# A change to a kernel

A Trainium2 kernel in Tile. Each change is traced through the code before it is run; then its result is given, and at the end why.

## The reference

~~~python
import numpy as np
import jax
import jax.numpy as jnp
def _softmax(x, axis=-1):
    return jax.nn.softmax(x, axis=axis)
def _gelu(x):
    return jax.nn.gelu(x, approximate=True)
def _silu(x):
    return jax.nn.silu(x)
def _sigmoid(x):
    return jax.nn.sigmoid(x)
def _layernorm(x, axis=-1, eps=1e-05):
    m = jnp.mean(x, axis=axis, keepdims=True)
    v = jnp.var(x, axis=axis, keepdims=True)
    return (x - m) / jnp.sqrt(v + eps)
def _scatter_add(tgt, idx, src, axis=0):
    return tgt.at[idx].add(src)
def _segment_sum(src, seg, n):
    return jax.ops.segment_sum(src, seg, n)
kernel_name = 'mk_seq_preln_d1_jaxref_r4_f49497'
def setup_inputs(seed: int=0):
    np.random.seed(seed)
    _w = jnp.asarray
    def _L0_attn_setup():
        import jax, jax.numpy as jnp
        import numpy as np
        D_MODEL = 512
        GN_EPS = 1e-05
        key = jax.random.key(seed)
        ks = jax.random.split(key, 6)
        B, T, D = (4, 512, D_MODEL)
        s = 1.0 / np.sqrt(D)
        return {'x': jax.random.normal(ks[0], (B, T, D), dtype=jnp.float32), 'Wr': jax.random.normal(ks[1], (D, D), dtype=jnp.float32) * s, 'Wk': jax.random.normal(ks[2], (D, D), dtype=jnp.float32) * s, 'Wv': jax.random.normal(ks[3], (D, D), dtype=jnp.float32) * s, 'Wo': jax.random.normal(ks[4], (D, D), dtype=jnp.float32) * s, 'decay': jnp.ones((D,), dtype=jnp.float32) * 0.99, 'gn_weight': jnp.ones((D,), dtype=jnp.float32), 'gn_bias': jnp.zeros((D,), dtype=jnp.float32)}
    _L0_attn_in = _L0_attn_setup()
    def _L0_ffn_setup():
        import jax, jax.numpy as jnp
        import numpy as np
        E = 64
        K = 4
        H = 512
        I = 384
        C = 64
        B, S = (1, 512)
        key = jax.random.key(seed)
        ks = jax.random.split(key, 8)
        sh = 1.0 / np.sqrt(H).astype(np.float32)
        si = 1.0 / np.sqrt(I).astype(np.float32)
        return {'x': jax.random.normal(ks[0], (B, S, H), jnp.float32), 'w_router': jax.random.normal(ks[1], (E, H), jnp.float32) * sh, 'w_gate': jax.random.normal(ks[2], (E, H, I), jnp.float32) * sh, 'w_up': jax.random.normal(ks[3], (E, H, I), jnp.float32) * sh, 'w_down': jax.random.normal(ks[4], (E, I, H), jnp.float32) * si, 'w_sh_gate': jax.random.normal(ks[5], (H, I), jnp.float32) * sh, 'w_sh_up': jax.random.normal(ks[6], (H, I), jnp.float32) * sh, 'w_sh_down': jax.random.normal(ks[7], (I, H), jnp.float32) * si}
    _L0_ffn_in = _L0_ffn_setup()
    _d = {'L0_attn_x': _L0_attn_in['x'], 'L0_attn_Wr': _L0_attn_in['Wr'], 'L0_attn_Wk': _L0_attn_in['Wk'], 'L0_attn_Wv': _L0_attn_in['Wv'], 'L0_attn_Wo': _L0_attn_in['Wo'], 'L0_attn_decay': _L0_attn_in['decay'], 'L0_attn_gn_weight': _L0_attn_in['gn_weight'], 'L0_attn_gn_bias': _L0_attn_in['gn_bias'], 'L0_ffn_w_router': _L0_ffn_in['w_router'], 'L0_ffn_w_gate': _L0_ffn_in['w_gate'], 'L0_ffn_w_up': _L0_ffn_in['w_up'], 'L0_ffn_w_down': _L0_ffn_in['w_down'], 'L0_ffn_w_sh_gate': _L0_ffn_in['w_sh_gate'], 'L0_ffn_w_sh_up': _L0_ffn_in['w_sh_up'], 'L0_ffn_w_sh_down': _L0_ffn_in['w_sh_down']}
    _x0 = _d['L0_attn_x']
    _d['L0_attn_x'] = jax.random.normal(jax.random.fold_in(jax.random.key(seed), 1), (2, 1024, 512), dtype=_x0.dtype)
    del _x0
    return _d
def reference(L0_attn_x, L0_attn_Wr, L0_attn_Wk, L0_attn_Wv, L0_attn_Wo, L0_attn_decay, L0_attn_gn_weight, L0_attn_gn_bias, L0_ffn_w_router, L0_ffn_w_gate, L0_ffn_w_up, L0_ffn_w_down, L0_ffn_w_sh_gate, L0_ffn_w_sh_up, L0_ffn_w_sh_down):
    def _L0_attn_ref(x, Wr, Wk, Wv, Wo, decay, gn_weight, gn_bias):
        import jax, jax.numpy as jnp
        import numpy as np
        D_MODEL = 512
        GN_EPS = 1e-05
        B, T, D = x.shape
        r = jax.nn.sigmoid(jnp.einsum('btd,ed->bte', x, Wr))
        k = jnp.einsum('btd,ed->bte', x, Wk)
        v = jnp.einsum('btd,ed->bte', x, Wv)
        d = jax.nn.sigmoid(decay)
        log_decay = jnp.log(jnp.clip(d, 1e-07, None))
        pos = jnp.arange(T, dtype=x.dtype)
        scale = jnp.exp(pos[:, None] * log_decay[None, :])
        scaled = k * v / jnp.clip(scale, 1e-10, None)[None]
        state = jnp.cumsum(scaled, axis=1) * scale[None]
        out = r * state
        mean = jnp.mean(out, axis=(1, 2), keepdims=True)
        var = jnp.mean(jnp.square(out - mean), axis=(1, 2), keepdims=True)
        normed = (out - mean) * jax.lax.rsqrt(var + GN_EPS)
        normed = normed * gn_weight + gn_bias
        return jnp.einsum('btd,ed->bte', normed, Wo)
    def _L0_ffn_ref(x, w_router, w_gate, w_up, w_down, w_sh_gate, w_sh_up, w_sh_down):
        import jax, jax.numpy as jnp
        import numpy as np
        E = 64
        K = 4
        H = 512
        I = 384
        C = 64
        B, S = (1, 512)
        b, s, h = x.shape
        xf = x.reshape(-1, h)
        T = xf.shape[0]
        P = T * K
        logits = xf @ w_router.T
        top_vals, top_idx = jax.lax.top_k(logits, K)
        w_tok = jax.nn.softmax(top_vals.astype(jnp.float32), axis=-1)
        e_flat = top_idx.reshape(-1)
        tok_flat = jnp.repeat(jnp.arange(T), K)
        w_flat = w_tok.reshape(-1)
        order = jnp.argsort(e_flat)
        tok_s = tok_flat[order]
        w_s = w_flat[order]
        counts = jnp.zeros((E,), jnp.int32).at[e_flat].add(1)
        offsets = jnp.cumsum(counts) - counts
        pos = offsets[:, None] + jnp.arange(C)[None, :]
        valid = jnp.arange(C)[None, :] < counts[:, None]
        pos_c = jnp.clip(pos, 0, P - 1)
        tok_ec = tok_s[pos_c]
        w_ec = jnp.where(valid, w_s[pos_c], 0.0)
        x_ec = xf[tok_ec]
        g = jax.nn.silu(jnp.einsum('ech,ehi->eci', x_ec, w_gate))
        u = jnp.einsum('ech,ehi->eci', x_ec, w_up)
        y = jnp.einsum('eci,eih->ech', g * u, w_down)
        contrib = (y * w_ec[..., None]).reshape(-1, h)
        combined = jnp.zeros_like(xf).at[tok_ec.reshape(-1)].add(contrib)
        sg = jax.nn.silu(xf @ w_sh_gate)
        su = xf @ w_sh_up
        combined = combined + sg * su @ w_sh_down
        return combined.reshape(b, s, h)
    x = L0_attn_x
    x = x + _L0_attn_ref(_layernorm(x, axis=-1), L0_attn_Wr, L0_attn_Wk, L0_attn_Wv, L0_attn_Wo, L0_attn_decay, L0_attn_gn_weight, L0_attn_gn_bias)
    x = x + _L0_ffn_ref(_layernorm(x, axis=-1), L0_ffn_w_router, L0_ffn_w_gate, L0_ffn_w_up, L0_ffn_w_down, L0_ffn_w_sh_gate, L0_ffn_w_sh_up, L0_ffn_w_sh_down)
    return x
_drawn_inputs = setup_inputs
def setup_inputs(seed=0):
    import zlib
    import numpy as np
    out = dict(_drawn_inputs(seed))
    spreads = {'L0_attn_decay': (0.9900000095367432, 0.2),
     'L0_attn_gn_weight': (1.0, 0.2),
     'L0_attn_gn_bias': (0.0, 0.1)}
    factors = {}
    for name, (base, spread) in spreads.items():
        noise = np.random.default_rng([zlib.crc32(name.encode()), seed]).standard_normal(out[name].shape)
        drawn = base * np.exp(spread * noise) if base else spread * noise
        out[name] = jnp.asarray(drawn.astype(out[name].dtype))
    for name, factor in factors.items():
        out[name] = (out[name] * factor).astype(out[name].dtype)
    return out
~~~

## The kernel

This version passes the check below.

~~~python
import math
from contextlib import ExitStack
import concourse.bass as bass
import concourse.tile as tile
from concourse import mybir
from concourse.masks import make_identity, make_upper_triangular
from concourse._compat import with_exitstack
F32 = mybir.dt.float32
F32R = mybir.dt.float32r
BF16 = mybir.dt.bfloat16
I32 = mybir.dt.int32
U32 = mybir.dt.uint32
AF = mybir.ActivationFunctionType
ALU = mybir.AluOpType
AX = mybir.AxisListType
PSUM = bass.MemoryType.PSUM
DRAM = bass.MemoryType.DRAM
LN_EPS = 1e-5
GN_EPS = 1e-5
SCALE_MIN = 1e-10
DECAY_MIN = 1e-7
LN2_HI = 0.693359375
LN2_LO = math.log(2.0) - LN2_HI
EXP_TERMS = 10
P = 128
B, T = 2, 1024
N, D, E, I = B * T, 512, 64, 384
K = 4
C = 64
KC = D // P
IC = I // P
G = 512
NT = N // P
NG = N // G
TG = G // P
GB = T // G
TB = T // P
SPARE = C
NW = KC * P
@with_exitstack
def preln_decay_attn_moe_kernel(
    ctx: ExitStack,
    tc: tile.TileContext,
    x: bass.AP,
    w_kvr: bass.AP,
    woT: bass.AP,
    decay: bass.AP,
    gn_w: bass.AP,
    gn_b: bass.AP,
    w_routerT: bass.AP,
    w_gate: bass.AP,
    w_up: bass.AP,
    w_down: bass.AP,
    w_sh_gate: bass.AP,
    w_sh_up: bass.AP,
    w_sh_down: bass.AP,
    out: bass.AP,
):
    nc = tc.nc
    const = ctx.enter_context(tc.tile_pool(name="const", bufs=1))
    small = ctx.enter_context(tc.tile_pool(name="small", bufs=3))
    dram = ctx.enter_context(tc.tile_pool(name="dram", bufs=1, space=DRAM))
    ps_tr = ctx.enter_context(tc.tile_pool(name="ps_tr", bufs=2, space=PSUM))
    ps_mm = ctx.enter_context(tc.tile_pool(name="ps_mm", bufs=5, space=PSUM))
    ps_tab = ctx.enter_context(tc.tile_pool(name="ps_tab", bufs=1, space=PSUM))
    acc = dram.tile([N + SPARE, D], F32, name="acc")
    xn_d = dram.tile([N + SPARE, D], F32, name="xn_d")
    def mm_tile(name):
        return ps_mm.tile([P, 512], F32, tag="mm", name=name)
    def tr_tile(name):
        return ps_tr.tile([P, 4, P], F32, tag="tr", name=name)
    ident = const.tile([P, P], F32, name="ident")
    make_identity(nc, ident)
    eps = const.tile([P, 1], F32, name="eps")
    nc.vector.memset(eps, LN_EPS)
    neg_half = const.tile([P, 1], F32, name="neg_half")
    nc.vector.memset(neg_half, -0.5)
    before = const.tile([P, P], BF16, name="before")
    ones_bf = const.tile([P, P], BF16, name="ones_bf")
    mean_mat = const.tile([P, P], F32, name="mean_mat")
    iota_e = const.tile([P, E], F32, name="iota_e")
    iota_c = const.tile([P, 2, C], F32, name="iota_c")
    tok_1 = const.tile([P, NT], F32, name="tok_1")
    spare_1 = const.tile([P, 1], F32, name="spare_1")
    w_rt = const.tile([P, KC, E], F32, name="w_rt")
    zero = const.tile([P, 1], F32, name="zero")
    nc.vector.memset(zero, 0.0)
    dec = const.tile([P, KC], F32, name="dec")
    gw = const.tile([P, KC], F32, name="gw")
    gb = const.tile([P, KC], F32, name="gb")
    dd = const.tile([P, KC], F32, name="dd")
    xn2T = {}
    xn2pool0 = ctx.enter_context(tc.tile_pool(name="xn2pool0", bufs=1))
    for g in range(GB):
        xn2T[g] = xn2pool0.tile([P, KC, G], F32, tag=f"xn2T_{g}", name=f"xn2T_{g}")
    def row_rstd(var, name):
        ve = small.tile([P, 1], F32, name=f"{name}_ve")
        nc.vector.tensor_scalar(ve, var, LN_EPS, None, ALU.add)
        rstd = small.tile([P, 1], F32, name=f"{name}_rstd")
        nc.gpsimd.tensor_tensor(rstd, ve, neg_half, ALU.pow)
        return rstd
    def row_stats(xt):
        st = small.tile([P, 6], F32, name="ln_st")
        nc.vector.bn_stats(st, xt)
        mv = small.tile([P, 2], F32, name="ln_mv")
        nc.vector.bn_aggr(mv, st)
        return mv[:, 0:1], row_rstd(mv[:, 1:2], "ln")
    def row_norm(xt, dst, mean, rstd):
        nmr = small.tile([P, 1], F32, name="ln_nmr")
        nc.vector.tensor_scalar(nmr, mean, rstd, -1.0, ALU.mult, ALU.mult)
        nc.scalar.activation(dst, xt, AF.Identity, bias=nmr, scale=rstd)
    def mm3(ps, lh, ll, rh, rl, first, last):
        nc.tensor.matmul(ps, lh, rh, start=first, stop=False)
        nc.tensor.matmul(ps, lh, rl, start=False, stop=False)
        nc.tensor.matmul(ps, ll, rh, start=False, stop=last)
    late = tc.alloc_tile_pool(name="late", bufs=1, side="right")
    lio = tc.alloc_tile_pool(name="lio", bufs=2, side="right")
    otp = tc.alloc_tile_pool(name="otp", bufs=10, side="right")
    aw = tc.alloc_tile_pool(name="aw", bufs=1)
    xin = tc.alloc_tile_pool(name="xin", bufs=3)
    xntp = tc.alloc_tile_pool(name="xntp", bufs=2)
    atmp = tc.alloc_tile_pool(name="atmp", bufs=2)
    xts = {}
    X2BUFS = 4
    def load_x(t):
        xt = xin.tile([P, D], F32, tag="x", name=f"x_{t}")
        nc.sync.dma_start(xt, x[t * P : (t + 1) * P, :])
        xts[t] = xt
    w_hl = [aw.tile([P, 2, 3, NW], F32R, tag=f"w_{c}", name=f"w_hl_{c}") for c in range(KC)]
    stages = {}
    def load_w(c):
        kv = otp.tile([P, 2, NW], F32, tag="oT", name=f"stage_kv_{c}")
        nc.sync.dma_start(kv, w_kvr[c, :, 0:2, :])
        r = otp.tile([P, NW], F32, tag="oT", name=f"stage_r_{c}")
        nc.sync.dma_start(r, w_kvr[c, :, 2, :])
        stages[c] = (kv, r)
    def split_w(c, lo_engine):
        kv, r = stages[c]
        nc.scalar.copy(w_hl[c][:, 0, 0:2, :], kv)
        lo_engine.tensor_tensor(w_hl[c][:, 1, 0:2, :], kv, w_hl[c][:, 0, 0:2, :].bitcast(F32), ALU.subtract)
        nc.scalar.copy(w_hl[c][:, 0, 2, :], r)
        lo_engine.tensor_tensor(w_hl[c][:, 1, 2, :], r, w_hl[c][:, 0, 2, :].bitcast(F32), ALU.subtract)
    load_x(0)
    load_x(1)
    load_x(2)
    load_w(0)
    load_x(3)
    nc.gpsimd.dma_start(dec, decay)
    nc.gpsimd.dma_start(gw, gn_w)
    nc.gpsimd.dma_start(gb, gn_b)
    xnTs = {}
    ln1 = {}
    def norm_stats(t):
        ln1[t] = row_stats(xts[t])
    def norm_apply(t):
        row_norm(xts[t], xts[t], *ln1.pop(t))
    def norm_turn(t):
        g, i = divmod(t, TG)
        if i == 0:
            xnTs[g] = xntp.tile([P, 2, KC, G], F32R, tag="xnT", name=f"xnT_{g}")
        xt = xts.pop(t)
        tr = tr_tile("tr_a")
        for c in range(KC):
            nc.tensor.transpose(tr[:, c, :], xt[:, c * P : (c + 1) * P], ident)
        cols = slice(i * P, (i + 1) * P)
        nc.scalar.copy(xnTs[g][:, 0, :, cols], tr)
        nc.vector.tensor_tensor(
            xnTs[g][:, 1, :, cols], tr, xnTs[g][:, 0, :, cols].bitcast(F32), ALU.subtract
        )
    for t in range(TG):
        norm_stats(t)
        if t > 0:
            norm_apply(t - 1)
            norm_turn(t - 1)
        if t == 0:
            split_w(0, nc.gpsimd)
        if t == 1:
            load_x(TG)
        if t == 2:
            load_x(TG + 1)
    norm_apply(TG - 1)
    norm_turn(TG - 1)
    z = small.tile([P, KC], F32, name="z")
    nc.vector.tensor_scalar(z, dec, -1.0, 80.0, ALU.mult, ALU.min)
    nc.vector.tensor_scalar(z, z, -80.0, None, ALU.max)
    n_i = small.tile([P, KC], I32, name="n_i")
    nc.vector.tensor_scalar(n_i, z, 1.0 / math.log(2.0), None, ALU.mult)
    n_f = small.tile([P, KC], F32, name="n_f")
    nc.vector.tensor_copy(n_f, n_i)
    f = small.tile([P, KC], F32, name="f")
    nc.vector.scalar_tensor_tensor(f, n_f, -LN2_HI, z, ALU.mult, ALU.add)
    nc.vector.scalar_tensor_tensor(f, n_f, -LN2_LO, f, ALU.mult, ALU.add)
    pow2 = small.tile([P, KC], I32, name="pow2")
    nc.vector.tensor_scalar(pow2, n_f, 127.0, float(1 << 23), ALU.add, ALU.mult)
    nc.vector.tensor_scalar(dd, f, 1.0 / math.factorial(EXP_TERMS), None, ALU.mult)
    for i in range(EXP_TERMS - 1, 0, -1):
        nc.vector.scalar_tensor_tensor(dd, dd, 1.0 / math.factorial(i), f, ALU.add, ALU.mult)
    nc.vector.scalar_tensor_tensor(dd, dd, 1.0, pow2.bitcast(F32), ALU.add, ALU.mult)
    nc.vector.tensor_scalar(dd, dd, 1.0, None, ALU.add)
    nc.vector.reciprocal(dd, dd)
    nc.vector.tensor_scalar(dd, dd, DECAY_MIN, None, ALU.max)
    before_f = otp.tile([P, P], F32, tag="oT", name="before_f")
    make_upper_triangular(nc, before_f, val=1.0, diag=False)
    nc.vector.tensor_copy(before, before_f)
    nc.vector.memset(ones_bf, 1.0)
    nc.vector.memset(mean_mat, 1.0 / P)
    nc.gpsimd.iota(
        iota_e, [[1, E]], base=0, channel_multiplier=0, allow_small_or_imprecise_dtypes=True
    )
    any_iota = dict(allow_small_or_imprecise_dtypes=True)
    nc.gpsimd.iota(iota_c, [[0, 2], [1, C]], base=0, channel_multiplier=0, **any_iota)
    nc.gpsimd.iota(tok_1, [[P, NT]], base=1, channel_multiplier=1, **any_iota)
    for h in range(2):
        nc.gpsimd.iota(spare_1[h * C : (h + 1) * C, :], [[0, 1]], base=N + 1, channel_multiplier=1, **any_iota)
    carry = late.tile([P, B, KC], F32, name="carry")
    w_end = late.tile([P, KC], F32, name="w_end")
    stats = [late.tile([P, GB, KC, 6], F32, name=f"st_{b}") for b in range(B)]
    outTs = {}
    def state_mm(g, c):
        xnT = xnTs[g]
        ps = {}
        for n, name in enumerate("kvr"):
            ps[name] = mm_tile(f"ps_{name}")
            for kc in range(KC):
                ws = slice(kc * P, (kc + 1) * P)
                mm3(
                    ps[name],
                    w_hl[c][:, 0, n, ws],
                    w_hl[c][:, 1, n, ws],
                    xnT[:, 0, kc, :],
                    xnT[:, 1, kc, :],
                    kc == 0,
                    kc == KC - 1,
                )
        return ps
    def state_rest(g, c, ps):
        b, h = divmod(g, GB)
        dcol = dd[:, c : c + 1].to_broadcast([P, G])
        kv = atmp.tile([P, G], F32, name="kv")
        if h == 0:
            nc.vector.memset(kv[:, 0:1], 1.0 / SCALE_MIN)
            nc.vector.tensor_tensor_scan(
                kv[:, 1:], dcol[:, 1:], zero.to_broadcast([P, G - 1]), kv[:, 0:1], ALU.mult, ALU.add
            )
            if b == 0:
                nc.vector.tensor_copy(w_end[:, c : c + 1], kv[:, G - 1 : G])
        else:
            nc.vector.tensor_tensor_scan(
                kv, dcol, zero.to_broadcast([P, G]), w_end[:, c : c + 1], ALU.mult, ALU.add
            )
        nc.vector.scalar_tensor_tensor(kv, kv, 1.0, ps["k"], ALU.min, ALU.mult)
        nc.vector.tensor_tensor(kv, kv, ps["v"], ALU.mult)
        r = atmp.tile([P, G], F32, name="r")
        nc.scalar.activation(r, ps["r"], AF.Sigmoid)
        nc.vector.tensor_tensor_scan(
            kv,
            dcol,
            kv,
            0.0 if h == 0 else carry[:, b, c : c + 1],
            ALU.mult,
            ALU.add,
        )
        if h < GB - 1:
            nc.vector.tensor_copy(carry[:, b, c : c + 1], kv[:, G - 1 : G])
        nc.gpsimd.tensor_tensor(r, r, kv, ALU.mult)
        nc.vector.bn_stats(stats[b][:, h, c, :], r)
        oT = otp.tile([P, 2, G], F32R, tag="oT", name=f"oT_{g}_{c}")
        nc.scalar.copy(oT[:, 0, :], r)
        nc.gpsimd.tensor_tensor(oT[:, 1, :], r, oT[:, 0, :].bitcast(F32), ALU.subtract)
        outTs[g, c] = oT
    wo_hl = late.tile([P, 2, KC, D], F32R, name="wo_hl")
    row_b = late.tile([P, D], F32, name="row_b")
    row_w = late.tile([P, D], F32, name="row_w")
    ones_r = late.tile([P, P], F32R, name="ones_r")
    ones_f = late.tile([P, P], F32, name="ones_f")
    nc.vector.memset(ones_f, 1.0)
    nc.vector.tensor_copy(ones_r, ones_f)
    def load_wo(c):
        st = otp.tile([P, 2, D], F32, tag="oT", name=f"stage_o_{c}")
        nc.sync.dma_start(st[:, 0, :], woT[c * P : (c + 1) * P, :])
        return st
    def prepare_wo(c, st):
        gbc = small.tile([P, P], F32, name="gbc", bufs=1)
        nc.vector.tensor_scalar(gbc, ones_f, gb[:, c : c + 1], None, ALU.mult)
        nc.vector.tensor_scalar(st[:, 1, :], st[:, 0, :], gw[:, c : c + 1], None, ALU.mult)
        nc.scalar.copy(wo_hl[:, 0, c, :], st[:, 1, :])
        nc.gpsimd.tensor_tensor(
            wo_hl[:, 1, c, :], st[:, 1, :], wo_hl[:, 0, c, :].bitcast(F32), ALU.subtract
        )
        pb = mm_tile("ps_rb")
        nc.tensor.matmul(pb, gbc, st[:, 0, :], start=True, stop=True)
        if c == 0:
            nc.scalar.copy(row_b, pb)
        else:
            nc.vector.tensor_tensor(row_b, row_b, pb, ALU.add)
    def sum_wo():
        pw = mm_tile("ps_rw")
        for c in range(KC):
            for h in range(2):
                nc.tensor.matmul(
                    pw,
                    ones_r,
                    wo_hl[:, h, c, :],
                    start=(c == 0 and h == 0),
                    stop=(c == KC - 1 and h == 1),
                )
        nc.scalar.copy(row_w, pw)
    gn = {}
    def group_norm(b):
        mv = small.tile([P, 2], F32, name="gn_mv")
        nc.vector.bn_aggr(mv, stats[b].rearrange("p h c s -> p (h c s)"))
        ps = mm_tile("ps_gn")
        nc.tensor.matmul(ps[:, 0:1], mean_mat, mv[:, 0:1], start=True, stop=True)
        nmean = small.tile([P, 1], F32, name="gn_nmean")
        nc.vector.tensor_scalar(nmean, ps[:, 0:1], -1.0, None, ALU.mult)
        dm = small.tile([P, 1], F32, name="gn_dm")
        nc.vector.tensor_tensor(dm, mv[:, 0:1], nmean, ALU.add)
        dev = small.tile([P, 1], F32, name="gn_dev")
        nc.vector.scalar_tensor_tensor(dev, dm, dm, mv[:, 1:2], ALU.mult, ALU.add)
        ps = mm_tile("ps_gn")
        nc.tensor.matmul(ps[:, 0:1], mean_mat, dev, start=True, stop=True)
        rstd = row_rstd(ps[:, 0:1], f"gn{b}")
        nmr = small.tile([P, 1], F32, name="gn_nmr")
        nc.vector.tensor_tensor(nmr, nmean, rstd, ALU.mult)
        row = late.tile([P, D], F32, name=f"gn_row", bufs=1)
        nc.vector.scalar_tensor_tensor(row, row_w, nmr, row_b, ALU.mult, ALU.add)
        gn[b] = (rstd, row)
    runs = {-1: None}
    table = ps_tab.tile([P, 512], F32, name="table")
    tiles = {}
    def out_load(t):
        xt = lio.tile([P, D], F32, tag="x2", name=f"x2_{t}", bufs=X2BUFS)
        nc.sync.dma_start(xt, x[t * P : (t + 1) * P, :])
        tiles[t] = dict(xt=xt)
    def out_mm(t):
        g, i = divmod(t, TG)
        cols = slice(i * P, (i + 1) * P)
        po = mm_tile("ps_o")
        for c in range(KC):
            mm3(
                po,
                outTs[g, c][:, 0, cols],
                outTs[g, c][:, 1, cols],
                wo_hl[:, 0, c, :],
                wo_hl[:, 1, c, :],
                c == 0,
                c == KC - 1,
            )
        tiles[t]["po"] = po
    def out_stats(t):
        q = tiles[t]
        rstd, row = gn[t // TB]
        xt = q["xt"]
        nc.gpsimd.tensor_tensor(xt, xt, row, ALU.add)
        nc.vector.scalar_tensor_tensor(xt, q["po"], rstd, xt, ALU.mult, ALU.add)
        nc.sync.dma_start(out[t * P : (t + 1) * P, :], xt)
        q["ln"] = row_stats(xt)
    def out_norm(t):
        q = tiles[t]
        xn = lio.tile([P, D], F32, tag="xn", name=f"xn_{t}")
        row_norm(q["xt"], xn, *q["ln"])
        nc.sync.dma_start(xn_d[t * P : (t + 1) * P, :], xn)
        q["xn"] = xn
    def out_turn(t):
        q = tiles[t]
        g, i = divmod(t, TG)
        tr = tr_tile("tr_b")
        for c in range(KC):
            nc.tensor.transpose(tr[:, c, :], q["xn"][:, c * P : (c + 1) * P], ident)
        q["xT"] = xn2T[g][:, :, i * P : (i + 1) * P]
        nc.scalar.copy(q["xT"], tr)
    def route_top(t):
        q = tiles[t]
        pl = mm_tile("ps_l")
        for c in range(KC):
            nc.tensor.matmul(
                pl[:, :E], q["xT"][:, c, :], w_rt[:, c, :], start=(c == 0), stop=(c == KC - 1)
            )
        top = small.tile([P, 8], F32, name="top")
        nc.vector.max(top, pl[:, :E])
        idx = small.tile([P, 8], U32, name="idx")
        nc.vector.max_index(idx, top, pl[:, :E])
        idx_f = small.tile([P, K], F32, name="idx_f")
        nc.vector.tensor_copy(idx_f, idx[:, :K])
        hot = small.tile([P, K, E], BF16, name="hot")
        nc.vector.tensor_tensor(
            hot,
            iota_e.unsqueeze(1).to_broadcast([P, K, E]),
            idx_f.unsqueeze(2).to_broadcast([P, K, E]),
            ALU.is_equal,
        )
        mask = small.tile([P, E], BF16, name="mask")
        with nc.allow_low_precision(reason="sums of ones, at most K"):
            nc.vector.tensor_reduce(mask, hot.rearrange("p k e -> p e k"), AX.X, ALU.add)
        zt = small.tile([P, K], F32, name="sm_z")
        nc.vector.tensor_scalar(zt, top[:, :K], top[:, 0:1], None, ALU.subtract)
        s = small.tile([P, K], F32, name="sm_s")
        nc.scalar.activation(s, zt, AF.Sigmoid)
        if t < NT - 1:
            if t == 0:
                runs[t] = mask
            else:
                runs[t] = small.tile([P, E], BF16, name="run")
                nc.vector.tensor_tensor(runs[t], runs[t - 1], mask, ALU.add)
        q.update(hot=hot, mask=mask, s=s)
    def route_slots(t):
        q = tiles.pop(t)
        hot, s = q["hot"], q["s"]
        pr = mm_tile("ps_rank")
        nc.tensor.matmul(pr[:, :E], before, q["mask"], start=True, stop=(t == 0))
        if t > 0:
            nc.tensor.matmul(pr[:, :E], ones_bf, runs[t - 1], start=False, stop=True)
        w = small.tile([P, K], F32, name="sm_q")
        nc.vector.tensor_scalar(w, s, -1.0, 1.0, ALU.mult, ALU.add)
        nc.vector.reciprocal(w, w)
        nc.vector.tensor_tensor(w, s, w, ALU.mult)
        tot = small.tile([P, 1], F32, name="sm_tot")
        nc.vector.tensor_reduce(tot, w, AX.X, ALU.add)
        nc.vector.reciprocal(tot, tot)
        vals = small.tile([P, K, 3], F32R, name="vals")
        nc.vector.tensor_copy(vals[:, :, 0], tok_1[:, t : t + 1].to_broadcast([P, K]))
        nc.vector.tensor_scalar(w, w, tot, None, ALU.mult)
        nc.vector.tensor_copy(vals[:, :, 1], w)
        nc.vector.tensor_tensor(vals[:, :, 2], w, vals[:, :, 1].bitcast(F32), ALU.subtract)
        entry = lio.tile([P, K, 3, E], F32R, name="entry")
        nc.gpsimd.tensor_tensor(
            entry,
            hot.unsqueeze(2).to_broadcast([P, K, 3, E]),
            vals.bitcast(F32).unsqueeze(3).to_broadcast([P, K, 3, E]),
            ALU.mult,
        )
        places = small.tile([P, K, E], F32, name="places", bufs=1)
        nc.vector.tensor_tensor(places, hot, pr[:, :E].unsqueeze(1).to_broadcast([P, K, E]), ALU.mult)
        rank = small.tile([P, K], F32, name="rank")
        nc.vector.tensor_reduce(rank, places, AX.X, ALU.add)
        at_rank = lio.tile([P, K, P], F32R, name="at_rank")
        nc.vector.tensor_tensor(
            at_rank,
            iota_c.rearrange("p h c -> p (h c)").unsqueeze(1).to_broadcast([P, K, P]),
            rank.unsqueeze(2).to_broadcast([P, K, P]),
            ALU.is_equal,
        )
        for k in range(K):
            nc.tensor.matmul(
                table[:, : 3 * E],
                at_rank[:, k, :],
                entry[:, k].rearrange("p v e -> p (v e)"),
                start=(t == 0 and k == 0),
                stop=(t == NT - 1 and k == K - 1),
            )
    zrow = otp.tile([P, D], F32, tag="oT", name="zrow")
    nc.gpsimd.memset(zrow, 0.0)
    for dst in (xn_d, out, acc):
        nc.sync.dma_start(dst[N : N + SPARE, :], zrow[:SPARE, :])
    for t in range(NT):
        nc.sync.dma_start(acc[t * P : (t + 1) * P, :], zrow)
    nc.sync.dma_start(w_rt, w_routerT.rearrange("(c p) e -> p c e", p=P))
    out_at = {}
    STEPS = NG * KC
    for t, step in enumerate((8, 8, 9, 9, 10, 11, 12, 13)):
        out_at[t] = step
    at = {}
    for t, step in out_at.items():
        for lag, fn in ((-1, out_load), (0, out_mm), (1, out_norm), (1, out_turn), (2, route_top), (3, route_slots)):
            at.setdefault(step + lag, []).append((lag, t, fn))
    stage_o = {}
    for s_ in range(STEPS):
        g, c = divmod(s_, KC)
        if s_ + 1 < KC:
            load_w(s_ + 1)
        if s_ + 6 < NT and s_ + 6 > TG:
            load_x(s_ + 6)
        if TG <= s_ + 5 < NT:
            norm_stats(s_ + 5)
            norm_apply(s_ + 5)
        if 3 <= s_ < 3 + KC:
            stage_o[s_ - 3] = load_wo(s_ - 3)
        ps = state_mm(g, c)
        now = sorted(at.get(s_, []), key=lambda q: (-q[0], q[1]))
        for lag, t, fn in now:
            if lag > 0:
                fn(t)
        if TG <= s_ + 4 < NT:
            norm_turn(s_ + 4)
        if s_ + 1 < KC:
            split_w(s_ + 1, nc.gpsimd)
        for lag, t, fn in now:
            if lag == 0:
                fn(t)
        state_rest(g, c, ps)
        if 4 <= s_ < 4 + KC:
            prepare_wo(s_ - 4, stage_o.pop(s_ - 4))
        if s_ == 8:
            sum_wo()
            group_norm(0)
        for lag, t, fn in now:
            if lag == 0:
                out_stats(t)
        for lag, t, fn in now:
            if lag < 0:
                fn(t)
        if s_ == STEPS - 1:
            for t in range(TB, TB + 3):
                out_load(t)
    atmp.release()
    xntp.release()
    xin.release()
    aw.release()
    keep = ctx.enter_context(tc.tile_pool(name="keep", bufs=1, reuse_waits="tile"))
    for g in range(GB, NG):
        xn2T[g] = keep.tile([P, KC, G], F32, tag=f"xn2T_{g}", name=f"xn2T_{g}")
    NBUF = 11
    ew = ctx.enter_context(tc.tile_pool(name="ew", bufs=NBUF, reuse_waits="tile"))
    SHW = KC * I
    loaded = {}
    IN_FLIGHT = 3
    flights = []
    def paced(dma):
        flights.append(dma.ins)
        if len(flights) > IN_FLIGHT:
            tc.add_manual_dep(
                dma.ins,
                flights[-1 - IN_FLIGHT].name,
                mybir.DependencyInfo(mybir.DependencyClass.Sync, mybir.DependencyReason.DATA),
                reason="pace",
            )
    def load(n, e):
        src, ch = ((w_gate, KC), (w_up, KC), (w_down, IC))[n]
        w = ew.tile([P, SHW], F32, tag="w", name=f"w{n}_{e}")
        paced(nc.sync.dma_start(w, src[e].rearrange("(p c) i -> p (c i)", c=ch)))
        loaded[n, e] = w.rearrange("p (c i) -> p c i", c=ch)
    NP = E // 2
    order = []
    for j in range(NP + 1):
        for n, jj in ((0, j), (1, j), (2, j - 1)):
            if 0 <= jj < NP:
                order += [(n, jj), (n, jj + NP)]
    n_loaded = 0
    def load_to(n):
        nonlocal n_loaded
        while n_loaded < min(n, len(order)):
            load(*order[n_loaded])
            n_loaded += 1
    load_to(NBUF)
    LAGS = ((out_mm, 0), (out_stats, 0), (out_norm, 1), (out_turn, 2), (route_top, 3), (route_slots, 4))
    for step in sorted(k for k in at if k >= STEPS):
        for lag, t, fn in at[step]:
            fn(t)
    for u in range(TB, NT + LAGS[-1][1]):
        if u + 3 < NT:
            out_load(u + 3)
        for fn, lag in (LAGS[0], *LAGS[:2:-1], LAGS[1], LAGS[2]):
            if TB <= u - lag < NT:
                fn(u - lag)
            if u == TB and fn is out_mm:
                group_norm(1)
    otp.release()
    lio.release()
    late.release()
    shw = tc.alloc_tile_pool(name="shw", bufs=1, side="right", reuse_waits="tile")
    sht = tc.alloc_tile_pool(name="sht", bufs=1, side="right", reuse_waits="tile")
    etmp = tc.alloc_tile_pool(name="etmp", bufs=2, side="right", reuse_waits="tile")
    wsh = [shw.tile([P, 2, SHW], F32R, name=f"wsh_{n}") for n in range(3)]
    def load_shared():
        for n, (src, ch) in enumerate(((w_sh_gate, KC), (w_sh_up, KC), (w_sh_down, IC))):
            st = ew.tile([P, SHW], F32, tag="w", name=f"stage_sh_{n}")
            paced(nc.sync.dma_start(st.rearrange("p (c i) -> p c i", c=ch), src.rearrange("(c p) i -> p c i", p=P)))
            nc.scalar.copy(wsh[n][:, 0, :], st)
            nc.vector.tensor_tensor(wsh[n][:, 1, :], st, wsh[n][:, 0, :].bitcast(F32), ALU.subtract)
    tok_s = const.tile([P, E], U32, name="tok_s")
    tok_g = const.tile([P, E // 2], U32, name="tok_g")
    w_g = const.tile([P, E // 2], F32, name="w_g")
    free = small.tile([P, E], F32, name="free")
    nc.vector.tensor_scalar(free, table[:, :E], 0.0, spare_1, ALU.is_equal, ALU.mult)
    nc.vector.scalar_tensor_tensor(tok_s, table[:, :E], -1.0, free, ALU.add, ALU.add)
    w_hi = small.tile([P, E], F32, name="w_hi")
    nc.vector.tensor_copy(w_hi, table[:, E : 2 * E])
    for h in range(2):
        rows, es = slice(h * C, (h + 1) * C), slice(h * (E // 2), (h + 1) * (E // 2))
        nc.vector.tensor_copy(tok_g[rows, :], tok_s[rows, es])
        nc.vector.tensor_tensor(
            w_g[rows, :], table[rows, 2 * E + h * (E // 2) : 2 * E + (h + 1) * (E // 2)], w_hi[rows, es], ALU.add
        )
    xhl = {}
    def shared_split(g):
        xhl[g] = sht.tile([P, 2, KC, G], F32R, tag="xhl", name=f"xhl_{g}")
        nc.scalar.copy(xhl[g][:, 0], xn2T[g])
        nc.vector.tensor_tensor(xhl[g][:, 1], xn2T[g], xhl[g][:, 0].bitcast(F32), ALU.subtract)
    def shared_hidden(g, ic, hT):
        pg, pu = mm_tile("ps_sg"), mm_tile("ps_su")
        for n, ps in ((0, pg), (1, pu)):
            for c in range(KC):
                cs = slice(c * I + ic * P, c * I + (ic + 1) * P)
                mm3(
                    ps,
                    wsh[n][:, 0, cs],
                    wsh[n][:, 1, cs],
                    xhl[g][:, 0, c, :],
                    xhl[g][:, 1, c, :],
                    c == 0,
                    c == KC - 1,
                )
        sg = etmp.tile([P, G], F32, name="sg", bufs=1)
        nc.scalar.activation(sg, pg, AF.Sigmoid)
        nc.vector.tensor_tensor(sg, sg, pg, ALU.mult)
        nc.vector.tensor_tensor(sg, sg, pu, ALU.mult)
        nc.scalar.copy(hT[:, 0, ic, :], sg)
        nc.vector.tensor_tensor(hT[:, 1, ic, :], sg, hT[:, 0, ic, :].bitcast(F32), ALU.subtract)
    def shared_down(g, i, hT):
        po = mm_tile("ps_so")
        cols = slice(i * P, (i + 1) * P)
        for ic in range(IC):
            ds = slice(ic * D, (ic + 1) * D)
            mm3(
                po,
                hT[:, 0, ic, cols],
                hT[:, 1, ic, cols],
                wsh[2][:, 0, ds],
                wsh[2][:, 1, ds],
                ic == 0,
                ic == IC - 1,
            )
        ysh = etmp.tile([P, D], F32, tag="y", name="ysh", bufs=3)
        nc.scalar.copy(ysh, po)
        t = g * TG + i
        dst = acc if t % 2 == 1 and t < NT - 2 else out
        nc.gpsimd.dma_start(dst[t * P : (t + 1) * P, :], ysh, accum_op=ALU.add)
    def shared_units():
        for g in range(NG):
            hT = sht.tile([P, 2, IC, G], F32R, tag="sh_hT", name=f"sh_hT_{g}")
            shared_split(g)
            for ic in range(IC):
                yield shared_hidden(g, ic, hT)
            for i in range(TG):
                yield shared_down(g, i, hT)
    def gather_pair(j):
        xg = etmp.tile([P, D], F32, tag="xg", name=f"xg_{j}", bufs=3)
        nc.gpsimd.indirect_dma_start(
            out=xg,
            out_offset=None,
            in_=xn_d,
            in_offset=bass.IndirectOffsetOnAxis(ap=tok_g[:, j : j + 1], axis=0),
        )
        return xg
    pairs = {}
    def pair_turn(j):
        tr = tr_tile("tr_x")
        xg = xgs.pop(j)
        for c in range(KC):
            nc.tensor.transpose(tr[:, c, :], xg[:, c:D:KC], ident)
        xgT = etmp.tile([P, KC, P], F32, name="xgT")
        nc.vector.tensor_copy(xgT, tr)
        pairs[j] = dict(xgT=xgT)
    def pair_in(j, k):
        q = pairs[j]
        q[k] = mm_tile(f"ps_{k}")
        for c in range(KC):
            for h in range(2):
                half = slice(h * C, (h + 1) * C)
                nc.tensor.matmul(
                    q[k][half, :I],
                    q["xgT"][:, c, half],
                    loaded[k, j + h * NP][:, c, :],
                    start=(c == 0),
                    stop=(c == KC - 1),
                )
    def pair_act(j):
        q = pairs[j]
        hg = etmp.tile([P, I], F32, name="hg")
        nc.scalar.activation(hg, q[0][:, :I], AF.Sigmoid)
        nc.vector.tensor_tensor(hg, hg, q[0][:, :I], ALU.mult)
        nc.vector.tensor_tensor(hg, hg, q[1][:, :I], ALU.mult)
        q["hg"] = hg
    def pair_turn_h(j):
        q = pairs[j]
        tr = tr_tile("tr_h")
        for c in range(IC):
            nc.tensor.transpose(tr[:, c, :], q["hg"][:, c:I:IC], ident)
        hT = etmp.tile([P, IC, P], F32, name="hT")
        nc.scalar.copy(hT, tr[:, :IC, :])
        q["hT"] = hT
    def pair_out(j):
        q = pairs.pop(j)
        py = mm_tile("ps_y")
        for c in range(IC):
            for h in range(2):
                half = slice(h * C, (h + 1) * C)
                nc.tensor.matmul(
                    py[half, :],
                    q["hT"][:, c, half],
                    loaded[2, j + h * NP][:, c, :],
                    start=(c == 0),
                    stop=(c == IC - 1),
                )
        y = etmp.tile([P, D], F32, tag="y", name="y", bufs=3)
        nc.scalar.activation(y, py, AF.Copy, scale=w_g[:, j : j + 1])
        for h in range(2):
            nc.gpsimd.indirect_dma_start(
                out=acc if h == 1 and j < MERGE else out,
                out_offset=bass.IndirectOffsetOnAxis(ap=tok_s[:C, j + h * NP : j + h * NP + 1], axis=0),
                in_=y[h * C : (h + 1) * C, :],
                in_offset=None,
                compute_op=ALU.add,
            )
    units = shared_units()
    MERGE = NP - 2
    FIRST = 4
    xgs = {}
    for j in range(2):
        xgs[j] = gather_pair(j)
    pair_turn(0)
    used = 0
    for j in range(NP + 1):
        if j + 2 < NP:
            xgs[j + 2] = gather_pair(j + 2)
        for k in range(2):
            if j < NP:
                pair_in(j, k)
                used += 2
                load_to(used + NBUF)
        if j < NP:
            pair_act(j)
        if j + 1 < NP:
            pair_turn(j + 1)
        if j >= FIRST:
            next(units, None)
        if j > 0:
            pair_out(j - 1)
            if j == MERGE:
                for g in range(NG):
                    rows = slice(g * G, (g + 1) * G)
                    dst, src = (m[rows, :].rearrange("(p a) d -> p (a d)", p=P) for m in (out, acc))
                    nc.gpsimd.dma_start(dst, src, accum_op=ALU.add, max_dma_last_dim=2048)
            used += 2
            load_to(used + NBUF)
        if j < NP:
            pair_turn_h(j)
        if j == 1:
            load_shared()
    for _ in units:
        pass
    etmp.release()
    sht.release()
    shw.release()
def kernel(**inputs):
    import numpy as np
    import concourse.bacc as bacc
    from concourse.bass_utils import run_bass_kernel_spmd
    def get(name):
        return np.asarray(inputs[name])
    def by_partition(v):
        return v.reshape(-1, 128).T
    def by_chunk(w):
        return w.reshape(KC, P, KC, P).transpose(0, 3, 2, 1)
    x = get("L0_attn_x")
    arrays = {
        "x": x.reshape(-1, x.shape[-1]),
        "w_kvr": np.stack([by_chunk(get(f"L0_attn_W{n}")) for n in "kvr"], axis=2).reshape(KC, P, 3, KC * P),
        "woT": get("L0_attn_Wo").T,
        "decay": by_partition(get("L0_attn_decay")),
        "gn_w": by_partition(get("L0_attn_gn_weight")),
        "gn_b": by_partition(get("L0_attn_gn_bias")),
        "w_routerT": get("L0_ffn_w_router").T,
        "w_gate": get("L0_ffn_w_gate"),
        "w_up": get("L0_ffn_w_up"),
        "w_down": get("L0_ffn_w_down"),
        "w_sh_gate": get("L0_ffn_w_sh_gate"),
        "w_sh_up": get("L0_ffn_w_sh_up"),
        "w_sh_down": get("L0_ffn_w_sh_down"),
    }
    nc = bacc.Bacc("TRN2", target_bir_lowering=False, num_devices=1)
    feed, args = {}, {}
    for name, a in arrays.items():
        a = np.ascontiguousarray(a)
        feed[f"in_{name}"] = a
        args[name] = nc.dram_tensor(
            f"in_{name}", a.shape, mybir.dt.from_np(a.dtype), kind="ExternalInput"
        ).ap()
    args["out"] = nc.dram_tensor("out_0", (N + SPARE, D), F32, kind="ExternalOutput").ap()
    with tile.TileContext(nc) as tc:
        preln_decay_attn_moe_kernel(tc, **args)
    r = run_bass_kernel_spmd(nc, [feed], core_ids=[0])
    return r.results[0]["out_0"][:N].reshape(x.shape)
~~~

## The check

Each version is built for the chip and then run in the instruction-level simulator with its race detector on. The run must end, and the outputs must be finite and agree with the reference within bounds. A version can fail by a data race, a semaphore race, a deadlock, NaN or inf, wrong values, a read of memory that it has not written, or a refusal by the build. The simulator fills memory that was never written with NaN and refuses most reads of bytes that still belong to an earlier tile. Tile gives a tile its slot at its first write; tiles of one tag take their slots in the order in which the code first writes them, while other ready work may be reordered; a deadlock over slots is found when the kernel is built. The race detector takes semaphore waits and drains, with what follows from them, as order. Queue order serves between TensorE's matmuls and transposes, except in the row-tile case below; on another engine it does not order a compute instruction's write after an earlier compute instruction's read, whatever the distance. It also counts as data races, when nothing orders them, two engines on one PSUM bank and 32-partition quadrant, reads included; two matmuls from different row tiles of one tiling mode into one bank and quadrant; and two Pool instructions in which different Q7 cores both read or both write the same 16 partitions, the cores being counted from each operand's start partition. A wait on an engine's compute instruction covers its earlier compute instructions. Most reads of SBUF or PSUM bytes last written under another tensor's name are refused, padding included.

## Change 1, to the kernel above

~~~diff
--- before.py
+++ after.py
@@ -448,12 +448,13 @@
                 start=(t == 0 and k == 0),
                 stop=(t == NT - 1 and k == K - 1),
             )
-    zrow = otp.tile([P, D], F32, tag="oT", name="zrow")
-    nc.gpsimd.memset(zrow, 0.0)
-    for dst in (xn_d, out, acc):
-        nc.sync.dma_start(dst[N : N + SPARE, :], zrow[:SPARE, :])
-    for t in range(NT):
-        nc.sync.dma_start(acc[t * P : (t + 1) * P, :], zrow)
+    def clear():
+        zrow = otp.tile([P, D], F32, tag="oT", name="zrow")
+        nc.gpsimd.memset(zrow, 0.0)
+        for dst in (xn_d, out, acc):
+            nc.sync.dma_start(dst[N : N + SPARE, :], zrow[:SPARE, :])
+        for t in range(NT):
+            nc.sync.dma_start(acc[t * P : (t + 1) * P, :], zrow)
     nc.sync.dma_start(w_rt, w_routerT.rearrange("(c p) e -> p c e", p=P))
     out_at = {}
     STEPS = NG * KC
@@ -490,6 +491,8 @@
         state_rest(g, c, ps)
         if 4 <= s_ < 4 + KC:
             prepare_wo(s_ - 4, stage_o.pop(s_ - 4))
+        if s_ == 6:
+            clear()
         if s_ == 8:
             sum_wo()
             group_norm(0)
@@ -703,7 +706,7 @@
                 compute_op=ALU.add,
             )
     units = shared_units()
-    MERGE = NP - 2
+    MERGE = NP - 5
     FIRST = 4
     xgs = {}
     for j in range(2):
~~~

### Trace

1. The hunks.
- Hunk 1 wraps the `zrow` block in `clear()`. It touches tag "oT" of `otp` (bufs=10), one Pool memset, 19 sync-queue DMAs, rows 2048..2111 of `xn_d`, `out`, `acc`, and rows 0..2047 of `acc`.
- Hunk 2 calls `clear()` at `s_ == 6`, after `prepare_wo(2, ...)`. The first write of `zrow` moves in the "oT" order.
- Hunk 3 sets `MERGE` from 30 to 27 (NP = 32). It touches the scatter target in `pair_out` and the trip at which `acc` is added into `out`.

2. Names in `clear()`. `otp`, `xn_d`, `out`, `acc` all exist at `s_ == 6`; `otp.release()` comes after the loop. `zrow` is [128, 512] fp32 in SBUF, legal for a Pool memset, and both sides of each DMA are fp32, so no cast is asked of the sync queue. The memset writes all of `zrow` under that name before the DMAs read it.

3. Can "oT" run out of slots? The outputs `oT_g_c` are long-lived. `oT_0_c` (steps 0..3) is read by `out_mm(0..3)` at steps 8, 8, 9, 9. `oT_1_c` (steps 4..7) is read by `out_mm(4..7)` at steps 10..13. Live count in code order:
- Steps 0..2: `oT_0_0..2`, plus `stage_kv`/`stage_r` of `load_w(s_+1)`, freed by `split_w` in the same step. At most 5, or 6 with `before_f`.
- Step 3: `stage_o_0`, `oT_0_3`: 5.
- Step 4: `stage_o_1`, `oT_1_0`: 7; `prepare_wo(0)` frees one: 6.
- Step 5: `stage_o_2`, `oT_1_1`: 8, then 7.
- Step 6: `stage_o_3`, `oT_1_2`: 9; `prepare_wo(2)` frees `stage_o_2`: 8; `zrow`: 9.
- Step 7: `oT_1_3`: 10 if `zrow` is still held; `prepare_wo(3)` frees `stage_o_3`: 9.
- Step 8: `oT_2_0`: 10 with `zrow`, 9 without.
- Step 9: `out_mm(2)`, `out_mm(3)` have lag 0 and stand before `state_rest`, so the four `oT_0_c` go before `oT_2_1` is written.
The peak is 10 of 10 in the worst case, so no tile has to wait for a slot whose release is coded later.

4. Does the release of `zrow` depend on later work? Its readers are the 19 DMAs. They depend on the memset only: no earlier instruction touches `acc` or the spare rows. The memset needs a slot, and step 3 shows 8 held at that point, with `stage_o_2` freed by instructions coded before it. On Pool the neighbours are the `wo_hl[:, 1, 2, :]` subtract before and the `r, r, kv` multiply of step 7 after; neither needs `zrow`. On the sync queue the neighbours are `load_x(12)` and `load_wo(3)` before, `load_x(13)` and `out_load(0)`, `out_load(1)` after. `load_x(12)` waits on an "x" slot (bufs=3) freed by `norm_turn(9)` of step 5 or `norm_turn(10)` of step 6, both coded ahead of `clear()` and independent of it. No cycle forms.

5. Does Tile take slots from a free pool or in strict rotation? Stage 1A allocates from the free pool, and first writes of one tag follow the code order. The count of step 3 is therefore the right test; a strict rotation of 10 could not hold `oT_0_0` across steps 0..9 in the passing code either, since more than 10 tiles are written in that span.

6. Who reads the zeroed rows first? The spare rows of `xn_d` are read by `gather_pair(0)`; those of `out` and `acc` by the scatters of `pair_out`; rows 0..2047 of `acc` by `pair_out(0)` at j = 1. All come after the step loop, so after `s_ == 6`. The first `out_stats` and `out_norm` stores come at steps 8 and 9, to rows below 2048, disjoint from the spare rows. Removing the early block removes its waits on the memset, and no later instruction shared a tile with it other than through these tensors.

7. Scatter targets with MERGE = 27: `out=acc if h == 1 and j < MERGE else out`, where `j` is the argument. The loop calls `pair_out(j - 1)` and then tests `if j == MERGE`.
- j = 1: `pair_out(0)`, h = 0 into `out`, h = 1 into `acc`.
- j = 27: `pair_out(26)`, 26 < 27, h = 1 into `acc`; the four merge DMAs follow.
- j = 28: `pair_out(27)`, both halves into `out`.
- j = 32: `pair_out(31)`, into `out`.
No expert scatter reaches `acc` after the merge.

8. The second writer of `acc` is `shared_down`: `dst = acc if t % 2 == 1 and t < NT - 2 else out`. So t = 1, 3, 5, 7, 9, 11, 13 go to `acc`; t = 15 fails `t < 14` and goes to `out`. Do all seven stand before the merge? `shared_units()` gives 3 + 4 = 7 units per group, 28 in all. In `yield shared_down(g, i, hT)` the call runs before the yield, so unit u is traced by the (u+1)-th `next`. With `FIRST = 4`, unit u is traced at j = u + 4, ahead of `pair_out` and the merge test in that trip.
- g = 0: hidden u = 0..2 (j = 4..6); down t = 0..3 at u = 3..6 (j = 7..10).
- g = 1: down t = 4..7 at u = 10..13 (j = 14..17).
- g = 2: down t = 8..11 at u = 17..20 (j = 21..24).
- g = 3: hidden u = 21..23 (j = 25..27); down t = 12 at j = 28, t = 13 at j = 29, t = 14 at j = 30, t = 15 at j = 31.

9. Check against the passing constant. With MERGE = 30 the last shared write to `acc`, t = 13 at j = 29, precedes the merge, and t = 14, 15 at j = 30, 31 go to `out`. That explains `t < NT - 2`, and the count agrees with the code.

10. With MERGE = 27 the merge of group 3 (rows 1536..2047) is traced at j = 27. `shared_down(3, 1, hT)` at j = 29 has t = 13, odd and below 14, and accumulates `ysh` into `acc[1664:1792]`. `acc` is a tile of the `dram` pool, so Tile orders this write after the merge's read of those rows. That makes it ordered, not a race. The merge runs only at `j == MERGE`, and nothing after the loop reads `acc`. The rows hold written, finite data. Tokens 1664..1791 of `out` never receive the shared expert's term.

11. Size of the loss. The input is layer-normed and weights are scaled by 1/sqrt(fan-in), so gate and up values are of order 1, their gated product has an rms near 0.6, and the down projection keeps about that scale. The missing term is about 0.6 per element on 128 of 2048 rows, against outputs of order 1 to 2.

12. Remaining accesses. After j = 27, scatters from `pair_out(27..31)` and `shared_down` for t = 12, 14, 15 accumulate into `out` beside the merge DMAs. The Trainium skill, "DMA: Bandwidth & Descriptors", warns that an accumulating DMA loses a write landing between its read and write unless a semaphore wait separates them. Each scatter names the whole of `out` as its destination, so Tile's access history sees the overlap and places the waits. No shapes or PSUM tiles change.

13. Weighing. Hunks 1 and 2 bring the "oT" tag to at most 10 of 10 slots with no cycle found; a slot deadlock at build is a small residual possibility. Hunk 3 drops the shared-expert term of tile 13 on every schedule. The run should build, end with finite values, and miss the reference on rows 1664..1791.

Verdict before the run: it gives wrong values (chance of passing: 3 in 100).

### Result

The version gave wrong values.

~~~text
output 0 (2, 1024, 512): relative error 9.453e-02 (under 2e-2 is asked for); farthest at (1, 732, 478): 0.43564191460609436 for -2.5285253524780273
~~~

## Trying a fix

Step 10 found this fault. The farthest element, (1, 732, 478), is token 1024 + 732 = 1756, inside its lost rows 1664..1791, and relative error 9.453e-02 suits step 11's estimate. The bound `t < NT - 2` must follow `MERGE` and send t = 13 to `out`.

~~~diff
--- before.py
+++ after.py
@@ -627,5 +627,5 @@
         nc.scalar.copy(ysh, po)
         t = g * TG + i
-        dst = acc if t % 2 == 1 and t < NT - 2 else out
+        dst = acc if t % 2 == 1 and t < NT - 4 else out
         nc.gpsimd.dma_start(dst[t * P : (t + 1) * P, :], ysh, accum_op=ALU.add)
     def shared_units():
~~~

With the bound at 12, the last shared write to `acc` is t = 11 at j = 24, before the merge at j = 27, and t = 13 joins t = 12, 14 and 15 in `out`. The new accumulate overlaps the merge and the scatters on `out`, which Tile orders as it does for t = 12. No tile, slot or shape changes. The failing run already got through the build, so a second hidden fault is the small risk left. Chance of passing: 95 in 100.

The patched version passed the check.

The run confirms that 12 as the bound closes the loss; the patched version was not run on a chip. The patch cures the fault and keeps all three hunks. It gives up one add into `acc`: t = 13 now adds into `out`. The bound `NT - 4` is still a constant beside `MERGE` and `FIRST`, so a further move of either needs a new count. No run tested `clear()` alone.

## Why change 1 failed

The rule comes from the code: `acc` reaches `out` only through the four DMAs under `if j == MERGE`, so a write to `acc` traced after them is never added. Before the change, `MERGE = NP - 2` placed the merge one trip after the last shared write to `acc`, and that margin protected the constant in `dst`. A chip would be harmed too (not run), since the program never adds the term.

The trace in hindsight. Step 10 decided it, on the unit count of step 8. Step 4 is false in naming the `r, r, kv` multiply of step 7 as the next Pool instruction after the memset: `norm_stats(12)` is coded earlier in step 7, and its `row_rstd` issues `nc.gpsimd.tensor_tensor(rstd, ve, neg_half, ALU.pow)` first. That instruction does not need `zrow` either, so the step's conclusion stands. Step 12 leaned on the tracking of indirect writes to `out`, which is not printed in the kernel. The failing run built and ended with a value message, which settles the "oT" slot deadlock doubt, and the patched version passed the whole check, race detector included, with `clear()` at `s_ == 6`.

To carry over. When a one-time merge of a scratch accumulator moves earlier in a loop, or a writer of it moves later, list every writer of that accumulator with the trip at which it is traced, including writers whose target is chosen by a separate constant such as `t < NT - 2`. Each must come before the merge or reach the final output in another way.
